# Four conditioned transformer layers: linear attention, MLPs, rotary and biased softmax attention

A Trainium2 kernel in raw Bass, and a series of changes to it. Each change is traced through the code, then its result is given.

The kernel keeps the activations in SBUF as 128 features by 512 tokens for two batches and gives each engine one program, ordered by counted semaphores. The tensor queue writes eight PSUM banks; the scalar engine takes exponentials, logarithms and copies, the vector engine does sums, maxima and scaling, GpSimd adds biases, and the sync queue loads weights and stages split queries and keys through DRAM. Softmax attention runs over 8 groups of 16 score blocks: `score` fills a ring of banks, the scalar engine writes `prob`, and `values` accumulates into bank 6 or 7 some steps later, as `back` sets. The first attention subtracts row maxima; the second picks at run time, by `flag`, between that program and a bounded one that multiplies the exponentials by exponentiated biases. In the bounded program `turn_sums`, `invert`, `spread` and `normalise` divide each group's output by its row sums.

## The inputs

The reference program's inputs, by name, type and shape:

~~~text
x: float32 [2, 512, 128]
cond_1024: float32 [2, 128]
fside_1x1xSxS_0: float32 [1, 1, 512, 512]
L0_cond_norm_g: float32 [128]
L0_cond_norm_b: float32 [128]
L0_cond_Wq: float32 [128, 128]
L0_cond_bq: float32 [128]
L0_cond_Wk: float32 [128, 128]
L0_cond_bk: float32 [128]
L0_cond_Wv: float32 [128, 128]
L0_cond_bv: float32 [128]
L0_cond_emb_W: float32 [128, 256]
L0_cond_emb_b: float32 [256]
L0_cond_sn_g: float32 [128]
L0_cond_sn_b: float32 [128]
L0_cond_out_W: float32 [128, 128]
L0_cond_out_b: float32 [128]
L1_cond_ada_w: float32 [128, 768]
L1_cond_ada_b: float32 [768]
L1_cond_ssm_w1: float32 [128, 128]
L1_cond_ssm_b1: float32 [128]
L1_cond_ssm_w2: float32 [128, 128]
L1_cond_ssm_b2: float32 [128]
L1_cond_ff_w1: float32 [128, 256]
L1_cond_ff_b1: float32 [256]
L1_cond_ff_w2: float32 [256, 128]
L1_cond_ff_b2: float32 [128]
L2_cond_norm1_g: float32 [128]
L2_cond_norm1_b: float32 [128]
L2_cond_Wq: float32 [128, 128]
L2_cond_Wk: float32 [128, 128]
L2_cond_Wv: float32 [128, 128]
L2_cond_Wo: float32 [128, 128]
L2_cond_norm2_g: float32 [128]
L2_cond_norm2_b: float32 [128]
L2_cond_W1: float32 [128, 512]
L2_cond_W2: float32 [512, 128]
L2_cond_ada_W: float32 [128, 768]
L2_cond_ada_b: float32 [768]
L3_cond_qkv_w: float32 [384, 128]
L3_cond_q_bias: float32 [128]
L3_cond_v_bias: float32 [128]
L3_cond_scale_mul: float32 [1, 16, 1, 1]
L3_cond_proj_w: float32 [128, 128]
L3_cond_proj_b: float32 [128]
L3_cond_fc1_w: float32 [512, 128]
L3_cond_fc1_b: float32 [512]
L3_cond_fc2_w: float32 [128, 512]
L3_cond_fc2_b: float32 [128]
L3_cond_ada_w: float32 [768, 128]
L3_cond_ada_b: float32 [768]
~~~

## The kernel

This version passes the check below. Parts that the changes do not touch are left out, as marked.

~~~python
from contextlib import ExitStack
import numpy as np
import concourse.bass as bass
from concourse import mybir
ALU = mybir.AluOpType
ACT = mybir.ActivationFunctionType
AX = mybir.AxisListType
F32 = mybir.dt.float32
F32R = mybir.dt.float32r
P = 128
B, T, H, DH = 2, 512, 16, 8
TT = T // P
HG = 4
NG = B * H // HG
NE = NG * HG * TT
GB = H // HG
SP = 32
ROLES = 4
SHIFT_ROLE = 3
RING = 3
LN_SCALE, ROOT_LN_SCALE = 2.0 ** 16, 2.0 ** 8
NPROB = 16
BOUND, BIAS_RANGE = 60.0, 80.0
BANKS = 3
LAG = 26
LN_EPS = [1e-5, 1e-5, 1e-6, 1e-6, 1e-5, 1e-5, 1e-6, 1e-6]
NLN = len(LN_EPS)
LN_STATE = [0, None, 1, 2, 3, 4, 5, 6]
SHIFTED = (0, 4, 6)
NMOD = 20
NUP = 7
NO_BIAS = (3, 4)
W_LOADS = [
    [("ones", 128), ("center", 128), ("cond", 2), ("scales", 16), ("vec", 100), ("mod0", 256), ("ident", 128), ("blocks", 128), ("l0_q", 128),
     ("l0_k", 128), ("l0_v", 128), ("l0_bq", 128), ("l0_bv", 128), ("l0_o", 128)],
    [("mod", 18 * 128), ("l1_a", 128), ("l1_b", 128), ("l1_c", 256), ("l1_d", 256)],
    [("cos", 512), ("sin", 512), ("qcos", 512), ("qsin", 512), ("l2_q", 128), ("l2_qr", 128), ("l2_k", 128),
     ("l2_kr", 128), ("l2_v", 128), ("l2_o", 512), ("sumsel", HG), ("sumwide", 128), ("l2_a", 512), ("l2_b", 512)],
    [("l3_q", 128), ("l3_k", 128), ("l3_v", 128), ("l3_bv", 128), ("l3_o", 512), ("l3_a", 512), ("l3_b", 512)],
]
NHID = 11
VEC = {}
_at = 0
# ... lines 44 to 47 left out
NVEC = 100
MLPS = [
# ... lines 50 to 54 left out
MLPS_BLOCKS = {m[2]: m[1] for m in MLPS}
def build(nc, xT, loads, bias_q, bias_k, rows_q, rows_k, out):
    ctx = ExitStack()
    with ctx:
        def sb(name, shape, dt=F32):
            return ctx.enter_context(nc.sbuf_tensor(name, shape, dt))
        def sem(name):
            return ctx.enter_context(nc.semaphore(name))
# ... lines 63 to 115 left out
        osb = [sb(f"osb{u}", [P, T]) for u in range(2)]
        inv = [sb(f"inv{u}", [P, TT * HG]) for u in range(2)]
        onorm = hid[:, :, :, :].rearrange("p a b t -> p (a b) t")
        junk = [sb(f"junk{n}", [P, T]) for n in range(2)]
        ctxm = junk[0][:, 0:B * P].rearrange("p (b n) -> p b n", b=B)
        bq_sb = wt["mod"][:, 0:TT * T].rearrange("p (q n) -> p q n", q=TT)
        bk_all = sb("bias_k", [P, TT, T])
        bk_sb = [bk_all[:, t, :] for t in range(TT)]
        qmul = sb("qmul", [P, 3])
        flag = sb("flag", [1, 1], mybir.dt.int32)
        smax = sb("smax", [1, 3])
        bmax = sb("bmax", [P, TT])
        bmin = sb("bmin", [P, TT])
        brange = sb("brange", [P, TT])
        over = sb("over", [P, 1])
        over_all = sb("over_all", [P, 1])
        scratch = {(a, t): nc.dram_tensor(f"split_{t}{a}", [NG * HG * DH, ROLES, T], F32).ap()
                   for a in range(2) for t in "qk"}
        ps = ctx.enter_context(nc.psum_tensor("ps", [P, 8, T], F32))
# ... lines 135 to 141 left out
        s_hbmm, s_hb = sem("hidden_bias_products"), sem("hidden_bias")
        s_m1, s_hid, s_m2 = sem("mlp_first"), sem("mlp_hidden"), sem("mlp_second")
        s_q0, s_k0, s_v0 = sem("l0_q"), sem("l0_k"), sem("l0_v")
        s_qstep, s_qd, s_qe, s_qp = sem("l0_q_steps"), sem("l0_q_shifted"), sem("l0_q_exp"), sem("l0_q_probs")
        s_kstep, s_kb, s_ke = sem("l0_k_steps"), sem("l0_k_shift"), sem("l0_k_exp")
        s_vtok, s_ktT, s_ktok, s_ctx, s_ctxm, s_qTp, s_qT, s_y, s_ysb, s_silh, s_o0 = (
            sem(n) for n in ("l0_v_ready", "l0_k_turned", "l0_k_tokens", "l0_ctx", "l0_ctx_ready", "l0_q_turned",
                             "l0_q_features", "l0_y", "l0_y_ready", "l0_silu", "l0_out"))
        s_rows = sem("rows_written")
        s_ones, s_qmul = sem("ones_rows"), sem("scale_clipped")
        att = []
        for a in range(3):
            att.append({n: sem(f"{n}{a}") for n in (
                "stage0", "stage1", "stage2", "b_raw", "b_exp", "pv", "o_copied", "o_spread",
                "o_norm") + (("bias_exp", "dv_biased", "gp_biased", "o_sum", "o_inv") if a == 2 else
                             ("mrow_in0", "mrow_in1", "a_score", "a_max", "nm_hi", "nm_lo", "m_turned", "m_row", "o_log", "o_rec"))})
            if a == 1:
                att[a]["b_score"] = sem("b_score1")
            if a < 2:
                att[a] |= {n: sem(f"{n}{a}") for n in (
                    "qkv", "rot", "qsum", "hi", "lo", "split_w0", "split_w1", "split_w2", "v_mm", "v_ready", "proj", "t1", "t2", "qf",
                    "nrm", "q_scale", "ln")}
        BOUNDED = 2
        s_flag0, s_over, s_flag, s_bmax, s_bshift, s_bdiag, s_bspread, s_bks = (
# ... lines 166 to 168 left out
        def w(name, a=0, n=P):
            return wt[name][:, a:a + n]
        def prob_of(e):
            return prob[e % NPROB // 2][:, e % 2, :]
        def out_bank(v, i):
            return 6 + i % 2 if v == BOUNDED else 6
        def turn_bank(v, i):
            return 6 + i % 2 if v == BOUNDED else 7
        def v1(name, k=0):
            return vec[:, VEC[name] + k:VEC[name] + k + 1]
        def x_ready(eng, k, b):
            if k == 0:
                eng.wait_ge(ld_x[b], 16)
            else:
                eng.wait_ge(s_x, 2 * (k - 1) + b + 1)
        def loaded(eng, name):
            eng.wait_ge(ld_w[load_of[name]], 16)
        def nth(n, b):
            return 2 * n + b + 1
        def by_bound(eng, program):
            eng.wait_ge(s_flag, 1)
            unbounded = eng.value_load(flag[0:1, 0:1], min_val=0, max_val=1)
            with eng.If(unbounded == 0):
                program(BOUNDED)
            with eng.Else():
                program(1)
        mlp_base, at = [], 0
        for m in MLPS:
            mlp_base.append(at)
            at += 2 * m[1]
        up_of_mlp = {m[6]: n for n, m in enumerate(MLPS)}
        block = ctx.enter_context(nc.Block())
        @block.sync
        def _(sp):
            sp.dma_start(state[0][:, 0, :], xT[:, 0, :]).then_inc(ld_x[0], 16)
            sp.dma_start(tiles[0][:], loads[0]).then_inc(ld_w[0], 16)
            sp.dma_start(state[0][:, 1, :], xT[:, 1, :]).then_inc(ld_x[1], 16)
            for n in range(1, len(W_LOADS)):
                sp.dma_start(tiles[n][:], loads[n]).then_inc(ld_w[n], 16)
            sp.dma_start(bk_all[:], bias_k).then_inc(ld_bk, 16)
            sp.wait_ge(s_modmm, 1)
            sp.dma_start(bq_sb, bias_q).then_inc(ld_bq, 16)
            for a in range(2):
                for t, rows in (("q", rows_q), ("k", rows_k)):
                    sp.dma_start(scratch[a, t][:, SHIFT_ROLE, :], rows).then_inc(s_rows, 16)
            for a in range(2):
                s = att[a]
                def send(piece):
                    b, rows = ((0, slice(0, SP)), (0, slice(SP, P)), (1, slice(0, P)))[piece]
                    count = rows.stop - rows.start
                    done = att[a][f"split_w{piece}"]
                    for t in range(2):
                        dst = scratch[a, "qk"[t]][b * P + rows.start:b * P + rows.stop]
                        sp.wait_ge(att[a]["hi"], 2 * b + t + 1)
                        sp.dma_start((dst[:, 0:2, :], dst[:, 0:3:2, :])[t],
                                     qh[t][rows, b, :].bitcast(F32).unsqueeze(1).to_broadcast([count, 2, T])).then_inc(done, 16)
                        sp.wait_ge(att[a]["lo"], 2 * b + t + 1)
                        sp.dma_start(dst[:, 2 - t, :], ql[t][rows, b, :].bitcast(F32)).then_inc(done, 16)
                def groups(v):
                    s = att[v]
                    def stage(i):
                        if i >= RING:
                            sp.wait_ge(s["b_raw"], 16 * (i - RING + 1))
                        if i in (0, 1, GB):
                            sp.wait_ge(att[a][f"split_w{(0, 1, GB).index(i)}"], 16 * 4)
                        done = s[f"stage{i % RING}"]
                        sp.dma_start(qg[i % RING][:].bitcast(F32),
                                     scratch[a, "q"][i * SP:(i + 1) * SP].rearrange("d r n -> (d r) n")).then_inc(done, 16)
                        for j in range(HG):
                            rows = slice(SP * j, SP * (j + 1))
                            sp.dma_start(kg[i % RING][rows, j, :].bitcast(F32), scratch[a, "k"][(i * HG + j) * DH:(i * HG + j + 1) * DH].rearrange("d r n -> (d r) n")
                                         ).then_inc(done, 16)
                    def stage_m(i):
                        sp.wait_ge(s["m_row"], i + 1)
                        for t in range(2):
                            sp.dma_start(qg[i % RING][SHIFT_ROLE + ROLES * t::SP, :].bitcast(F32),
                                         mrow[i % 2][t * HG:(t + 1) * HG, :].bitcast(F32)).then_inc(s[f"mrow_in{i % 2}"], 16)
                    stage(0)
                    send(1)
                    stage(1)
                    send(2)
                    if v != BOUNDED:
                        stage_m(0)
                    for i in range(NG):
                        if i + 2 < NG:
                            stage(i + 2)
                        if v != BOUNDED and i + 1 < NG:
                            stage_m(i + 1)
                send(0)
                sp.wait_ge(s_rows, 64)
                if a == 0:
                    sp.wait_ge(s_ones, RING)
                    groups(0)
                else:
                    by_bound(sp, groups)
            for b in range(B):
                x_ready(sp, NUP, b)
                sp.dma_start(out[:, b, :], state[NUP % 2][:, b, :]).then_inc(s_out, 16)
            sp.wait_ge(s_out, 16 * B)
        @block.tensor
        def _(pe):
            mm = nc.tensor.matmul
            def center(n, b):
                if LN_STATE[n] is None:
                    pe.wait_ge(s_ysb, b + 1)
                    src = ysb
                else:
                    x_ready(pe, LN_STATE[n], b)
                    src = state[LN_STATE[n] % 2]
                mm(ps[:, b, :], center_w, src[:, b, :], start=True, stop=True).then_inc(s_xc, 1)
            def variance(n, b):
                pe.wait_ge(s_sq, nth(n, b))
                mm(ps[:, 2 + b, :], ones, sq[:, b, :], start=True, stop=True).then_inc(s_var, 1)
            def norm(n):
                for b in range(B):
                    center(n, b)
                for b in range(B):
                    variance(n, b)
            def mlp_first(m, b, j):
# ... lines 288 to 291 left out
                if c >= 4:
                    pe.wait_ge(s_hid, mlp_base[m] + c - 3)
                mm(ps[:, 4 + c % 4, :], w(w1, j * P), xm[:, b, :], start=True, stop=True).then_inc(s_m1, 1)
            def mlp_second(m):
                _, nb, _, w2, _, _, _ = MLPS[m]
# ... lines 297 to 299 left out
                return term
            def branch_and_norm(terms, term, done, n, following=None):
                for j in range(terms):
                    last = term(0, j)
                last.then_inc(done, 1)
                for j in range(terms):
                    if j == 1 and n is not None:
                        center(n, 0)
                    if j == 2 and n is not None:
                        variance(n, 0)
                    last = term(1, j)
                last.then_inc(done, 1)
                if n is None:
                    return
                if terms == 1:
                    center(n, 0)
                if terms == 2:
                    variance(n, 0)
                center(n, 1)
                if terms == 1:
                    variance(n, 0)
                if following is not None:
                    mlp_first(following, 0, 0)
                variance(n, 1)
            def mlp(m, n, begun=0, following=None):
                nb = MLPS[m][1]
                for c in range(begun, 2 * nb):
                    mlp_first(m, c // nb, c % nb)
                branch_and_norm(nb, mlp_second(m), s_m2, n, following)
            def attention(a):
                s = att[a]
                def softmax(v):
                    s = att[v]
                    ring = 2 * BANKS if v == BOUNDED else BANKS
                    def a_block(n):
                        i, qt, j = n // 16, n % 16 // 4, n % 4
                        if n % 16 == 0:
                            pe.wait_ge(s[f"stage{i % RING}"], (1 + HG) * 16 * (i // RING + 1))
                        if n >= BANKS:
                            pe.wait_ge(s["a_max"], n - BANKS + 1)
                        mm(ps[:, BANKS + n % BANKS, :], qg[i % RING][:, qt * P:(qt + 1) * P], kg[i % RING][:, j, :],
                           start=True, stop=True).then_inc(s["a_score"], 1)
                    def turn_max(i):
                        pe.wait_ge(s["nm_lo"], i + 1)
                        if i >= 1:
                            pe.wait_ge(s["m_row"], i)
                        if i >= 3:
                            pe.wait_ge(s["o_log"], i - 2)
                        for qt in range(TT):
                            last = nc.tensor.transpose(ps[0:2 * HG, 7, qt * P:(qt + 1) * P],
                                                       nmx[i % 2][:, qt, :, :].rearrange("p t j -> p (t j)").bitcast(F32),
                                                       ident)
                        last.then_inc(s["m_turned"], 1)
                    def score(e):
                        i, kt, j = e // 16, e % 16 // 4, e % 4
                        if e % 16 == 0:
                            if v == BOUNDED:
                                pe.wait_ge(s[f"stage{i % RING}"], (1 + HG) * 16 * (i // RING + 1))
                            else:
                                pe.wait_ge(s[f"mrow_in{i % 2}"], 32 * (i // 2 + 1))
                        if e >= ring:
                            pe.wait_ge(s["b_exp"], e - ring + 1)
                        mm(ps[:, e % ring, :], kg[i % RING][:, j, kt * P:(kt + 1) * P], qg[i % RING][:],
                           start=True, stop=True).then_inc(s["b_raw"], 1)
                    def values(n):
                        i, kt = n // TT, n % TT
                        if v == BOUNDED:
                            pe.wait_ge(s["dv_biased"], 3 * (n + 1))
                            pe.wait_ge(s["gp_biased"], n + 1)
                        else:
                            pe.wait_ge(s["b_exp"], 4 * n + 4)
                        if kt == 0:
                            pe.wait_ge(att[a]["v_ready"], TT * (1 + i // GB))
                            if v == BOUNDED and i >= 2:
                                pe.wait_ge(s["o_norm"], i - 1)
                            if v != BOUNDED and i >= 1:
                                pe.wait_ge(s["o_copied"], i)
                        for j in range(HG):
                            last = mm(ps[SP * j:SP * (j + 1), out_bank(v, i), :], vx[:, i, kt, j, :], prob_of(4 * n + j),
                                      start=(kt == 0), stop=(kt == TT - 1))
                        last.then_inc(s["pv"], 1)
                    def turn_sums(i):
                        pe.wait_ge(s["o_copied"], i + 1)
                        for qt in range(TT):
                            last = mm(ps[:, turn_bank(v, i), qt * HG:(qt + 1) * HG], osb[i % 2][:, qt * P:(qt + 1) * P], sumsel,
                                      start=True, stop=True)
                        last.then_inc(s["o_sum"], 1)
                    def spread_sums(i):
                        pe.wait_ge(s["o_copied"], i + 1)
                        if i >= 1:
                            pe.wait_ge(s["o_log"], i)
                        pe.wait_ge(s["m_row"], min(i + 3, NG))
                        mm(ps[:, 7, :], wt["sumwide"], osb[i % 2][:], start=True, stop=True).then_inc(s["o_spread"], 1)
                    def spread(i):
                        pe.wait_ge(s["o_inv"], i + 1)
                        for qt in range(TT):
                            for j in range(HG):
                                wide = inv[i % 2][:, qt * HG + j:qt * HG + j + 1].to_broadcast([P, SP])
                                last = mm(ps[SP * j:SP * (j + 1), turn_bank(v, i), qt * P:(qt + 1) * P], wide, ident, start=True, stop=True)
                        last.then_inc(s["o_spread"], 1)
                    pe.wait_ge(att[a]["rot"], (8, 2)[a])
                    pe.wait_ge(att[a]["qf"], 4)
                    pe.wait_ge(att[a]["v_ready"], B * TT)
                    if v != BOUNDED:
                        for n in range(LAG):
                            if n == 20:
                                turn_max(0)
                            a_block(n)
                    back = 13 if v == BOUNDED else ring + 3
                    for e in range(NE + back - 2):
                        i = e // 16
                        if e < NE:
                            score(e)
                        if v != BOUNDED and e + LAG < NE:
                            a_block(e + LAG)
                        if e >= back and (e - back) % 4 == 0:
                            values((e - back) // 4)
                        if v != BOUNDED and e % 16 == 9 and i + 1 < NG:
                            turn_max(i + 1)
                        if v == 0 and e == NE - 8:
                            pe.wait_ge(s_bdiag, TT)
                            mm(ps[:, BANKS, :], ones, diag[:], start=True, stop=True).then_inc(s_bspread, 1)
                            pe.wait_ge(s_flag0, 3)
                            mm(ps[:, BANKS + 1, 0:1], ones, over_all[:], start=True, stop=True).then_inc(s_over, 1)
                        if v != BOUNDED and e % 16 == 13 and 1 <= i < NG:
                            spread_sums(i - 1)
                        if v == BOUNDED and e % 16 == 3 and 2 <= i:
                            turn_sums(i - 2)
                        if v == BOUNDED and e % 16 == 7 and 2 <= i:
                            spread(i - 2)
                    if v == BOUNDED:
                        turn_sums(NG - 1)
                        spread(NG - 1)
                    else:
                        spread_sums(NG - 1)
                    def project(b, g):
                        pe.wait_ge(s["o_norm"], b * GB + g + 1)
                        return mm(ps[:, b, :], w(("l2_o", "l3_o")[a], g * P), onorm[:, b * GB + g, :],
                                  start=(g == 0), stop=(g == GB - 1))
                    branch_and_norm(GB, project, att[a]["proj"], (5, 7)[a], following=(2, 3)[a])
                if a == 0:
                    for b in range(B):
# ... lines 442 to 444 left out
                        for n, name in enumerate(("l2_q", "l2_qr", "l2_k", "l2_kr")):
                            if b:
                                pe.wait_ge(s["rot"], n + 1)
                            mm(ps[:, 4 + n, :], w(name), xm[:, b, :], start=True, stop=True).then_inc(s["qkv"], 1)
                        for t in range(TT):
                            last = mm(ps[:, b, t * P:(t + 1) * P], xm[:, b, t * P:(t + 1) * P], w("l2_v"),
                                      start=True, stop=True)
                        last.then_inc(s["v_mm"], 1)
                else:
                    for b in range(B):
                        pe.wait_ge(s_ln, nth(6, b))
                        for n, name in enumerate(("l3_q", "l3_k")):
                            mm(ps[:, 4 + 2 * b + n, :], w(name), xm[:, b, :], start=True, stop=True).then_inc(s["qkv"], 1)
                        for t in range(TT):
                            last = mm(ps[:, b, t * P:(t + 1) * P], xm[:, b, t * P:(t + 1) * P], w("l3_v"),
                                      start=True, stop=True)
                        last.then_inc(s["v_mm"], 1)
                        for n in range(2 * b, 2 * b + 2):
                            pe.wait_ge(s["t1"], n + 1)
                            if n >= 2:
                                pe.wait_ge(s["t2"], n - 1)
                            mm(ps[:, 2 + n % 2, :], blocks, (xc, sq)[n % 2][:, n // 2, :],
                               start=True, stop=True).then_inc(s["qsum"], 1)
                if a == 0:
                    softmax(0)
                else:
                    by_bound(pe, softmax)
            loaded(pe, "ones")
            pe.wait_ge(s_silc, 1)
            norm(0)
            for b in range(B):
                pe.wait_ge(s_ln, nth(0, b))
                for t in range(TT):
                    last = mm(ps[:, 4 + b, t * P:(t + 1) * P], xm[:, b, t * P:(t + 1) * P], w("l0_q"), start=True, stop=True)
                last.then_inc(s_q0, 1)
                for t in range(TT):
                    last = mm(ps[:, b, t * P:(t + 1) * P], xm[:, b, t * P:(t + 1) * P], w("l0_v"), start=True, stop=True)
                last.then_inc(s_v0, 1)
                mm(ps[:, 2 + b, :], w("l0_k"), xm[:, b, :], start=True, stop=True).then_inc(s_k0, 1)
            for j in range(NMOD):
                if j == 2:
                    loaded(pe, "mod")
                wj = w("mod0", j * P) if j < 2 else w("mod", (j - 2) * P)
                last = mm(ps[:, 7, 2 * j:2 * j + 2], wj, silc[:], start=True, stop=True)
            last.then_inc(s_modmm, 1)
            pe.wait_ge(s_mod, 1)
            for b in range(B):
                pe.wait_ge(s_ke, b + 1)
                for t in range(TT):
                    last = nc.tensor.transpose(ps[:, 6 + b, t * P:(t + 1) * P], ke[:, b, t * P:(t + 1) * P], ident)
                last.then_inc(s_ktT, 1)
            for b in range(B):
                pe.wait_ge(s_ktok, b + 1)
                pe.wait_ge(s_vtok, b + 1)
                for t in range(TT):
                    last = mm(ps[:, b, 0:P], ktok[:, b, t * P:(t + 1) * P], vtok[:, b, t * P:(t + 1) * P],
                              start=(t == 0), stop=(t == TT - 1))
                last.then_inc(s_ctx, 1)
            for b in range(B):
                pe.wait_ge(s_qp, b + 1)
                for t in range(TT):
                    last = nc.tensor.transpose(ps[:, 4 + b, t * P:(t + 1) * P], qp[:, b, t * P:(t + 1) * P], ident)
                last.then_inc(s_qTp, 1)
            for b in range(B):
                pe.wait_ge(s_qT, b + 1)
                pe.wait_ge(s_ctxm, b + 1)
                mm(ps[:, 2 + b, :], ctxm[:, b, :], qT[:, b, :], start=True, stop=True).then_inc(s_y, 1)
            norm(1)
            pe.wait_ge(s_modok, 6)
            for n, _, w1, _, first, _, _ in MLPS:
                loaded(pe, w1)
                for j in range(MLPS_BLOCKS[w1]):
                    c = first + j
                    last = mm(ps[:, 7, 2 * c:2 * c + 2], w(w1, j * P), ln_b[:, n, :], start=True, stop=True)
            last.then_inc(s_hbmm, 1)
            def l0_out(b, _):
                pe.wait_ge(s_silh, b + 1)
                return mm(ps[:, b, :], w("l0_o"), silh[:, b, :], start=True, stop=True)
            branch_and_norm(1, l0_out, s_o0, 2)
            mlp(0, 3)
            mlp(1, 4)
            attention(0)
            mlp(2, 6, begun=1)
            loaded(pe, "l3_q")
            attention(1)
            mlp(3, None, begun=1)
        @block.vector
        def _(dv):
            V = nc.vector
            def norm(n, b):
                dv.wait_ge(s_rstd, nth(n, b))
                dv.wait_ge(s_xc, nth(n, b))
                if n in SHIFTED:
                    V.scalar_tensor_tensor(out=xn[:, b, :], in0=ps[:, b, :], scalar=ln_a[:, n, b:b + 1],
                                           in1=rstd[:, b, :], op0=ALU.mult, op1=ALU.mult).then_inc(s_xnn, 1)
                    dv.wait_ge(s_xnn, nth(SHIFTED.index(n), b))
                    V.tensor_scalar(xm[:, b, :], xn[:, b, :], ln_b[:, n, b:b + 1], None, ALU.add).then_inc(s_ln, 1)
                else:
                    V.scalar_tensor_tensor(out=xm[:, b, :], in0=ps[:, b, :], scalar=ln_a[:, n, b:b + 1],
                                           in1=rstd[:, b, :], op0=ALU.mult, op1=ALU.mult).then_inc(s_ln, 1)
# ... lines 545 to 554 left out
            def update_and_norm(k, ready, base, n):
                for b in range(B):
                    update(k, b, ready, base)
                for b in range(B):
                    if n is not None:
                        norm(n, b)
            def split_pair(s, b, t, src, ready, count):
                dv.wait_ge(ready, count)
                dv.wait_ge(s["hi"], 2 * b + t + 1)
                V.tensor_tensor(ql[t][:, b, :], src, qh[t][:, b, :].bitcast(F32), ALU.subtract).then_inc(s["lo"], 1)
            def attention(a):
                s = att[a]
# ... lines 567 to 610 left out
                def softmax(v):
                    s = att[v]
                    def maximum(n):
# ... lines 614 to 617 left out
                        if v == 0:
                            V.tensor_reduce(dst, bank, AX.X, ALU.max).then_inc(s["a_max"], 1)
                        else:
                            if n >= 2:
# ... lines 622 to 630 left out
                            dv.wait_ge(s["nm_hi"], i + 1)
                            V.scalar_tensor_tensor(out=nmx[i % 2][:, :, 1, :], in0=m, scalar=-1.0,
                                                   in1=nmx[i % 2][:, :, 0, :].bitcast(F32), op0=ALU.mult,
                                                   op1=ALU.subtract).then_inc(s["nm_lo"], 1)
                    def invert(i):
                        dv.wait_ge(s["o_sum"], i + 1)
                        if i >= 2:
                            dv.wait_ge(s["o_spread"], i - 1)
                        V.reciprocal(inv[i % 2][:], ps[:, turn_bank(v, i), 0:TT * HG]).then_inc(s["o_inv"], 1)
                    def normalise(i):
                        if v == BOUNDED:
                            dv.wait_ge(s["o_spread"], i + 1)
                            by = ps[:, turn_bank(v, i), :]
                        else:
                            dv.wait_ge(s["o_rec"], i + 1)
                            by = rstd[:, i % 2, :]
                        V.tensor_tensor(onorm[:, i, :], osb[i % 2][:], by, ALU.mult).then_inc(s["o_norm"], 1)
                    def add_bias(e):
                        bank = ps[:, e % BANKS, :]
                        dv.wait_ge(s["b_raw"], e + 1)
                        V.tensor_tensor(bank, bank, bk_sb[e % 16 // 4], ALU.add).then_inc(s["b_score"], 1)
                    if v != BOUNDED:
                        for n in range(NE):
# ... lines 654 to 670 left out
                    else:
                        for n in range(NE // HG):
                            i, kt = n // TT, n % TT
                            if n == 0:
                                dv.wait_ge(s["bias_exp"], TT)
                            dv.wait_ge(s["b_exp"], 4 * n + 2)
                            pair = prob[4 * n % NPROB // 2]
# ... lines 678 to 720 left out
            dv.wait_ge(ld_w[0], 16)
            V.tensor_reduce(smax[:, 0:1], wt["scales"][0:1, :], AX.X, ALU.max).then_inc(s_flag0, 1)
            dv.wait_ge(s_flag0, 1)
            V.tensor_scalar(smax[:, 1:2], smax[:, 0:1], float(np.log(BOUND)), None, ALU.is_gt).then_inc(s_flag0, 1)
            dv.wait_ge(ld_w[0], 16)
            V.tensor_copy(ln_a[:, 0, :], vec[:, VEC["g"]:VEC["g"] + 2]).then_inc(s_modok, 1)
            V.tensor_copy(ln_b[:, 0, :], vec[:, VEC["b"]:VEC["b"] + 2]).then_inc(s_modok, 1)
            V.tensor_copy(gate[:, 0, :], wt["cond"]).then_inc(s_modok, 1)
            dv.wait_ge(s_modok, 2)
            for b in range(B):
                norm(0, b)
            for b in range(B):
                dv.wait_ge(s_k0, b + 1)
                V.tensor_reduce(kmx[:, b, 0:1], ps[:, 2 + b, :], AX.X, ALU.max).then_inc(s_kstep, 1)
                dv.wait_ge(s_kstep, 2 * b + 1)
                V.tensor_tensor(kmx[:, b, 1:2], kmx[:, b, 0:1], v1("bk"), ALU.add).then_inc(s_kstep, 1)
                dv.wait_ge(s_kstep, 2 * b + 2)
                V.tensor_tensor(kmx[:, b, 2:3], v1("bk"), kmx[:, b, 1:2], ALU.subtract).then_inc(s_kb, 1)
            h8 = "p (h d) -> p h d"
            for b in range(B):
                dv.wait_ge(s_q0, b + 1)
                V.tensor_tensor(qs[:, b, :].rearrange("p (t n) -> p t n", t=TT),
                                ps[:, 4 + b, :].rearrange("p (t n) -> p t n", t=TT),
                                wt["l0_bq"].unsqueeze(1).to_broadcast([P, TT, P]), ALU.add).then_inc(s_qstep, 1)
                dv.wait_ge(s_qstep, 2 * b + 1)
                V.tensor_reduce(qmx[:, b, :], qs[:, b, :].rearrange(h8, d=DH), AX.X, ALU.max).then_inc(s_qstep, 1)
                dv.wait_ge(s_qstep, 2 * b + 2)
                V.tensor_tensor(qd[:, b, :].rearrange(h8, d=DH), qs[:, b, :].rearrange(h8, d=DH),
                                qmx[:, b, :].unsqueeze(2).to_broadcast([P, TT * H, DH]), ALU.subtract).then_inc(s_qd, 1)
            dv.wait_ge(s_modmm, 1)
            V.tensor_tensor(mods[:], ps[:, 7, 0:2 * NMOD].rearrange("p (m b) -> p m b", b=B),
# ... lines 752 to 808 left out
        def _(act):
            A = nc.scalar.activation
            def log_exp_table():
                nc.scalar.preload_act_table_set("natural_log_exp_and_others")
            def norm(n, terms=1):
                log_exp_table()
                def square(b):
                    act.wait_ge(s_xc, nth(n, b))
                    A(sq[:, b, :], ps[:, b, :], ACT.Square).then_inc(s_sq, 1)
                square(0)
                if terms == 1:
                    square(1)
                for b in range(B):
                    if terms > 1 and b == 1:
                        square(1)
                    act.wait_ge(s_var, nth(n, b))
                    A(lnv[:, b, :], ps[:, 2 + b, :], ACT.Ln, bias=v1("eps", n)).then_inc(s_lnv, 1)
                    act.wait_ge(s_lnv, nth(n, b))
                    A(rstd[:, b, :], lnv[:, b, :], ACT.Exp, scale=-0.5).then_inc(s_rstd, 1)
            def mlp(m):
                _, nb, _, _, bias, func, _ = MLPS[m]
                base = mlp_base[m]
                if m == 0:
                    act.wait_ge(s_hb, 1)
                for b in range(B):
                    for j in range(nb):
                        act.wait_ge(s_m1, base + b * nb + j + 1)
                        A(hid[:, j, b, :], ps[:, 4 + (b * nb + j) % 4, :], func,
                          bias=hid_b[:, bias + j, b:b + 1]).then_inc(s_hid, 1)
# ... lines 838 to 869 left out
                def softmax(v):
                    s = att[v]
                    ring = 2 * BANKS if v == BOUNDED else BANKS
                    def m_row(i):
                        act.wait_ge(s["m_turned"], i + 1)
                        if i >= 2:
                            act.wait_ge(s[f"mrow_in{i % 2}"], 32 * (i // 2))
                        A(mrow[i % 2][:], ps[0:2 * HG, 7, :], ACT.Copy).then_inc(s["m_row"], 1)
                    def copy_o(i):
                        act.wait_ge(s["pv"], TT * (i + 1))
                        if i >= 2:
                            act.wait_ge(s["o_norm"], i - 1)
                        A(osb[i % 2][:], ps[:, out_bank(v, i), :], ACT.Copy).then_inc(s["o_copied"], 1)
                    def invert(i):
                        act.wait_ge(s["o_spread"], i + 1)
                        A(lnv[:, i % 2, :], ps[:, 7, :], ACT.Ln).then_inc(s["o_log"], 1)
                        act.wait_ge(s["o_log"], i + 1)
                        if i >= 2:
                            act.wait_ge(s["o_norm"], i - 1)
                        A(rstd[:, i % 2, :], lnv[:, i % 2, :], ACT.Exp, scale=-1.0).then_inc(s["o_rec"], 1)
                    if v != BOUNDED:
                        m_row(0)
                    if v == BOUNDED:
                        for t in range(TT):
                            act.wait_ge(s_bks, t + 1)
                            A(bk_sb[t], bk_sb[t], ACT.Exp).then_inc(s["bias_exp"], 1)
                        for n in range(NE // 2):
                            i, c = n // 8, n % 8
                            act.wait_ge(s["b_raw"], 2 * n + 2)
                            if 2 * n >= NPROB:
                                act.wait_ge(s["pv"], (2 * n - NPROB) // 4 + 1)
                            A(prob[n % (NPROB // 2)][:], ps[:, 2 * n % ring:2 * n % ring + 2, :],
                              ACT.Exp).then_inc(s["b_exp"], 2)
                            if c == 5 and i >= 1:
                                copy_o(i - 1)
                    else:
                        for e in range(NE):
                            i = e // 16
                            if v == 1:
                                act.wait_ge(s["b_score"], e + 1)
                            else:
                                act.wait_ge(s["b_raw"], e + 1)
                            if e >= NPROB:
                                act.wait_ge(s["pv"], (e - NPROB) // 4 + 1)
                            A(prob_of(e), ps[:, e % ring, :], ACT.Exp).then_inc(s["b_exp"], 1)
                            if e % 16 == 4 and i >= 1:
                                copy_o(i - 1)
                            if e % 16 == 8 and i + 1 < NG:
                                m_row(i + 1)
                            if e % 16 == 13 and i >= 1:
                                invert(i - 1)
                    copy_o(NG - 1)
                    if v != BOUNDED:
                        invert(NG - 1)
# ... lines 924 to 961 left out
        def _(gp):
            G = nc.gpsimd
            for u in range(RING):
                G.memset(kg[u][:].bitcast(F32), 0.0).then_inc(s_ones, 1)
            G.memset(vx[:, :, :, :, DH:DH + 1], 1.0).then_inc(s_ones, 1)
            G.memset(vx[:, :, :, :, DH + 1:SP], 0.0).then_inc(s_ones, 1)
            gp.wait_ge(ld_w[0], 16)
            G.tensor_scalar(qmul[:, 0:1], v1("scale"), float(np.log(100.0)), None, ALU.min).then_inc(s_qmul, 1)
            def biased(k):
                for b in range(B):
                    x_ready(gp, k, b)
                    G.tensor_scalar(state_b[:, b, :], state[k % 2][:, b, :], gate_b[:, k, b:b + 1], None,
                                    ALU.add).then_inc(s_xb, 1)
            def attention(a):
                s = att[a]
                def softmax(v):
                    s = att[v]
                    if v == BOUNDED:
                        gp.wait_ge(s["bias_exp"], TT)
                        for n in range(NE // HG):
                            i, kt = n // TT, n % TT
                            gp.wait_ge(s["b_exp"], 4 * n + 4)
                            G.tensor_tensor(prob_of(4 * n + 3), prob_of(4 * n + 3), bk_sb[kt],
                                            ALU.mult).then_inc(s["gp_biased"], 1)
                if a == 1:
                    by_bound(gp, softmax)
            gp.wait_ge(s_modok, 6)
            biased(0)
            biased(1)
            biased(2)
            attention(0)
            biased(5)
            attention(1)
            biased(6)
def kernel(**inputs):
# ... lines 997 to 1004 left out
    def blocked(w):
        return w.reshape(-1, P, w.shape[1]).transpose(1, 0, 2).reshape(P, -1)
# ... lines 1007 to 1011 left out
    cos, sin = np.tile(cos, (H, 1)), np.tile(sin, (H, 1))
# ... lines 1013 to 1025 left out
    def twice(cols):
        return np.stack([c for c in cols for _ in range(B)], 1)
    vec = np.zeros((P, NVEC), f)
    def put(name, cols):
        cols = cols.reshape(P, -1)
        vec[:, VEC[name]:VEC[name] + cols.shape[1]] = cols
# ... lines 1032 to 1036 left out
    put("eps", np.tile(np.array(LN_EPS, f), (P, 1)))
# ... lines 1038 to 1041 left out
    put("scale", np.repeat(d["L3_cond_scale_mul"].reshape(H), DH))
    def wide(row):
        return np.tile(row[None], (P, 1))
    blk = np.kron(np.eye(H, dtype=f), np.ones((DH, DH), f))
    sel = np.zeros((P, HG), f)
    for j in range(HG):
        sel[SP * j + DH, j] = 1
    qkv = d["L3_cond_qkv_w"].T
    parts = {
        "ones": np.full((P, P), 1.0 / P, f), "center": np.eye(P, dtype=f) - f(1.0 / P), "cond": d["cond_1024"].T, "scales": wide(d["L3_cond_scale_mul"].reshape(H)), "vec": vec, "mod0": mod[:, 0:2].reshape(P, -1),
        "mod": mod[:, 2:].reshape(P, -1), "ident": np.eye(P, dtype=f), "blocks": blk, "sumsel": sel, "sumwide": np.repeat(sel, SP, 1),
        "l0_q": d["L0_cond_Wq"], "l0_k": d["L0_cond_Wk"], "l0_v": d["L0_cond_Wv"], "l0_bq": wide(d["L0_cond_bq"]),
        "l0_bv": wide(d["L0_cond_bv"]), "l0_o": d["L0_cond_out_W"],
        "l1_a": d["L1_cond_ssm_w1"], "l1_b": d["L1_cond_ssm_w2"], "l1_c": d["L1_cond_ff_w1"], "l1_d": blocked(d["L1_cond_ff_w2"]),
        "cos": cos, "sin": sin, "qcos": cos * root, "qsin": sin * root,
        "l2_q": d["L2_cond_Wq"], "l2_qr": d["L2_cond_Wq"][:, turn], "l2_k": d["L2_cond_Wk"], "l2_kr": d["L2_cond_Wk"][:, turn],
        "l2_v": d["L2_cond_Wv"], "l2_o": strips(d["L2_cond_Wo"]), "l2_a": d["L2_cond_W1"], "l2_b": blocked(d["L2_cond_W2"]),
        "l3_q": qkv[:, :P], "l3_k": qkv[:, P:2 * P], "l3_v": qkv[:, 2 * P:], "l3_bv": wide(d["L3_cond_v_bias"]),
        "l3_o": strips(d["L3_cond_proj_w"].T), "l3_a": d["L3_cond_fc1_w"].T, "l3_b": blocked(d["L3_cond_fc2_w"].T),
# ... lines 1061 to 1068 left out
    arrays["rows_k"] = np.tile((np.arange(DH) < 2).astype(f)[None, :, None], (NG * HG, 1, T)).reshape(-1, T)
    nc = bacc.Bacc("TRN2", target_bir_lowering=False, num_devices=1)
    ap = {n: nc.dram_tensor(n, a.shape, F32, kind="ExternalInput").ap() for n, a in arrays.items()}
    out = nc.dram_tensor("outT", [P, B, T], F32, kind="ExternalOutput").ap()
# ... lines 1073 to 1077 left out
~~~

## The check

Each version is built for the chip and then run in the instruction-level simulator with its race detector on. The run must end, and the outputs must be finite and agree with the reference within bounds. A version can fail by a data race (a PSUM bank conflict among them), a semaphore race, a deadlock, NaN or inf, wrong values, a read of memory that it has not written, or a refusal by the build. The simulator fills memory that was never written with NaN and refuses most reads of bytes that still belong to an earlier tile.

## Change 1, to the kernel above

~~~diff
--- before.py
+++ after.py
@@ -19,6 +19,7 @@
 SHIFT_ROLE = 3
 RING = 3
 LN_SCALE, ROOT_LN_SCALE = 2.0 ** 16, 2.0 ** 8
+WARM = (8, 5, 4)
 NPROB = 16
 BOUND, BIAS_RANGE = 60.0, 80.0
 BANKS = 3
@@ -31,7 +32,8 @@
 NUP = 7
 NO_BIAS = (3, 4)
 W_LOADS = [
-    [("ones", 128), ("center", 128), ("cond", 2), ("scales", 16), ("vec", 100), ("mod0", 256), ("ident", 128), ("blocks", 128), ("l0_q", 128),
+    [("ones", 128), ("center", 128), ("cond", 2), ("scales", 16), ("vec", 100)],
+    [("mod0", 256), ("ident", 128), ("blocks", 128), ("l0_q", 128),
      ("l0_k", 128), ("l0_v", 128), ("l0_bq", 128), ("l0_bv", 128), ("l0_o", 128)],
     [("mod", 18 * 128), ("l1_a", 128), ("l1_b", 128), ("l1_c", 256), ("l1_d", 256)],
     [("cos", 512), ("sin", 512), ("qcos", 512), ("qsin", 512), ("l2_q", 128), ("l2_qr", 128), ("l2_k", 128),
@@ -122,6 +124,7 @@
         bk_all = sb("bias_k", [P, TT, T])
         bk_sb = [bk_all[:, t, :] for t in range(TT)]
         qmul = sb("qmul", [P, 3])
+        warm = sb("warm", [P, T], mybir.dt.bfloat16)
         flag = sb("flag", [1, 1], mybir.dt.int32)
         smax = sb("smax", [1, 3])
         bmax = sb("bmax", [P, TT])
@@ -148,6 +151,7 @@
             sem(n) for n in ("l0_v_ready", "l0_k_turned", "l0_k_tokens", "l0_ctx", "l0_ctx_ready", "l0_q_turned",
                              "l0_q_features", "l0_y", "l0_y_ready", "l0_silu", "l0_out"))
         s_rows = sem("rows_written")
+        s_warm = sem("warm_zeros")
         s_ones, s_qmul = sem("ones_rows"), sem("scale_clipped")
         att = []
         for a in range(3):
@@ -268,6 +272,9 @@
         @block.tensor
         def _(pe):
             mm = nc.tensor.matmul
+            def keep_warm(count, bank):
+                for _ in range(count):
+                    mm(ps[:, bank, :], warm[:, 0:P], warm[:], start=True, stop=True)
             def center(n, b):
                 if LN_STATE[n] is None:
                     pe.wait_ge(s_ysb, b + 1)
@@ -405,7 +412,7 @@
                             if n == 20:
                                 turn_max(0)
                             a_block(n)
-                    back = 13 if v == BOUNDED else ring + 3
+                    back = 9 if v == BOUNDED else ring + 3
                     for e in range(NE + back - 2):
                         i = e // 16
                         if e < NE:
@@ -427,6 +434,7 @@
                             turn_sums(i - 2)
                         if v == BOUNDED and e % 16 == 7 and 2 <= i:
                             spread(i - 2)
+                    keep_warm(WARM[2], 5)
                     if v == BOUNDED:
                         turn_sums(NG - 1)
                         spread(NG - 1)
@@ -469,9 +477,12 @@
                     softmax(0)
                 else:
                     by_bound(pe, softmax)
+            pe.wait_ge(s_warm, 1)
+            keep_warm(WARM[0], 7)
             loaded(pe, "ones")
             pe.wait_ge(s_silc, 1)
             norm(0)
+            loaded(pe, "l0_q")
             for b in range(B):
                 pe.wait_ge(s_ln, nth(0, b))
                 for t in range(TT):
@@ -520,6 +531,7 @@
             def l0_out(b, _):
                 pe.wait_ge(s_silh, b + 1)
                 return mm(ps[:, b, :], w("l0_o"), silh[:, b, :], start=True, stop=True)
+            keep_warm(WARM[1], 6)
             branch_and_norm(1, l0_out, s_o0, 2)
             mlp(0, 3)
             mlp(1, 4)
@@ -531,6 +543,7 @@
         @block.vector
         def _(dv):
             V = nc.vector
+            V.memset(warm[:], 0.0).then_inc(s_warm, 1)
             def norm(n, b):
                 dv.wait_ge(s_rstd, nth(n, b))
                 dv.wait_ge(s_xc, nth(n, b))
@@ -729,6 +742,7 @@
             dv.wait_ge(s_modok, 2)
             for b in range(B):
                 norm(0, b)
+            loaded(dv, "l0_bq")
             for b in range(B):
                 dv.wait_ge(s_k0, b + 1)
                 V.tensor_reduce(kmx[:, b, 0:1], ps[:, 2 + b, :], AX.X, ALU.max).then_inc(s_kstep, 1)
~~~

The first load is split in two, zero-operand matmuls from `warm` are added to the tensor queue at three points, and `back` for `BOUNDED` becomes 9. Two things are to be checked: whether the loop over `range(NE + back - 2)` still issues every `turn_sums` and `spread` that `o_sum` and `o_spread` waits count on, and whether every reader of the second tile waits for its load.

`NE` is 128, so with `back = 9` the bounded loop runs `e` from 0 to 134. `values(31)` stands at 9 + 4·31 = 133 and `turn_sums(6)` at 131, both inside. `spread(i - 2)` is issued at 39, 55, 71, 87, 103 and 119, which are `spread(0)` to `spread(5)`; `spread(6)` belongs to 135, outside the range. One `spread(7)` follows the loop. `o_spread` can therefore receive 7 increments, while `normalise(7)` waits for 8.

With `normalise(6)` ahead of `invert(7)` on the vector queue, `normalise(6)` waits for 7 with 6 given. `invert(7)` behind it never raises `o_inv` to 8, and the tensor queue halts in `spread(7)`, which carries the seventh increment. With `invert(7)` ahead, the seventh arrives and `normalise(7)` waits for an eighth. Either way `project(1, 3)` never sees `o_norm` at 8.

The second tile is covered: `loaded(pe, "l0_q")` precedes the first `w("l0_q")`, and `loaded(dv, "l0_bq")` precedes the read of `wt["l0_bq"]`. The bounded branch cannot end.

Verdict: it deadlocks.

Result: the version deadlocked.

~~~text
DeadlockException: Deadlock detected!
simulate(): machine quiescent with 55 timeline(s) still parked — deadlock:
  core 0 I-2052: parked on DeviceAcquire { device: Engine { engine: PE, component: WAIT_STAGE }, role: OTHER, parts: DeviceParts { mask: 65535, mode: 0 } }
  core 0 I-2052: parked on SemWait { wait: SyncWait { sync_type: semaphore, id: 238, ant_name: Some("o_inv2"), wait_mode: sem_ge_imm, wait_value: Some(8), wait_reg: None }, receive_overhead_ns: 29 }
  core 0 I-2053: parked on DeviceAcquire { device: Engine { engine: PE, component: WAIT_STAGE }, role: OTHER, parts: DeviceParts { mask: 65535, mode: 0 } }
  core 0 I-2054: parked on DeviceAcquire { device: Engine { engine: PE, component: WAIT_STAGE }, role: OTHER, parts: DeviceParts { mask: 65535, mode: 0 } }
[cut]
~~~

## Change 2, to the kernel above

~~~diff
--- before.py
+++ after.py
@@ -19,6 +19,7 @@
 SHIFT_ROLE = 3
 RING = 3
 LN_SCALE, ROOT_LN_SCALE = 2.0 ** 16, 2.0 ** 8
+WARM = (8, 0, 4)
 NPROB = 16
 BOUND, BIAS_RANGE = 60.0, 80.0
 BANKS = 3
@@ -31,7 +32,8 @@
 NUP = 7
 NO_BIAS = (3, 4)
 W_LOADS = [
-    [("ones", 128), ("center", 128), ("cond", 2), ("scales", 16), ("vec", 100), ("mod0", 256), ("ident", 128), ("blocks", 128), ("l0_q", 128),
+    [("ones", 128), ("center", 128), ("cond", 2), ("scales", 16), ("vec", 100)],
+    [("mod0", 256), ("ident", 128), ("blocks", 128), ("l0_q", 128),
      ("l0_k", 128), ("l0_v", 128), ("l0_bq", 128), ("l0_bv", 128), ("l0_o", 128)],
     [("mod", 18 * 128), ("l1_a", 128), ("l1_b", 128), ("l1_c", 256), ("l1_d", 256)],
     [("cos", 512), ("sin", 512), ("qcos", 512), ("qsin", 512), ("l2_q", 128), ("l2_qr", 128), ("l2_k", 128),
@@ -122,6 +124,7 @@
         bk_all = sb("bias_k", [P, TT, T])
         bk_sb = [bk_all[:, t, :] for t in range(TT)]
         qmul = sb("qmul", [P, 3])
+        warm = sb("warm", [P, T], mybir.dt.bfloat16)
         flag = sb("flag", [1, 1], mybir.dt.int32)
         smax = sb("smax", [1, 3])
         bmax = sb("bmax", [P, TT])
@@ -148,6 +151,7 @@
             sem(n) for n in ("l0_v_ready", "l0_k_turned", "l0_k_tokens", "l0_ctx", "l0_ctx_ready", "l0_q_turned",
                              "l0_q_features", "l0_y", "l0_y_ready", "l0_silu", "l0_out"))
         s_rows = sem("rows_written")
+        s_warm = sem("warm_zeros")
         s_ones, s_qmul = sem("ones_rows"), sem("scale_clipped")
         att = []
         for a in range(3):
@@ -268,6 +272,9 @@
         @block.tensor
         def _(pe):
             mm = nc.tensor.matmul
+            def keep_warm(count, bank):
+                for _ in range(count):
+                    mm(ps[:, bank, :], warm[:, 0:P], warm[:], start=True, stop=True)
             def center(n, b):
                 if LN_STATE[n] is None:
                     pe.wait_ge(s_ysb, b + 1)
@@ -427,6 +434,7 @@
                             turn_sums(i - 2)
                         if v == BOUNDED and e % 16 == 7 and 2 <= i:
                             spread(i - 2)
+                    keep_warm(WARM[2], 5)
                     if v == BOUNDED:
                         turn_sums(NG - 1)
                         spread(NG - 1)
@@ -469,9 +477,12 @@
                     softmax(0)
                 else:
                     by_bound(pe, softmax)
+            pe.wait_ge(s_warm, 1)
+            keep_warm(WARM[0], 7)
             loaded(pe, "ones")
             pe.wait_ge(s_silc, 1)
             norm(0)
+            loaded(pe, "l0_q")
             for b in range(B):
                 pe.wait_ge(s_ln, nth(0, b))
                 for t in range(TT):
@@ -520,6 +531,7 @@
             def l0_out(b, _):
                 pe.wait_ge(s_silh, b + 1)
                 return mm(ps[:, b, :], w("l0_o"), silh[:, b, :], start=True, stop=True)
+            keep_warm(WARM[1], 6)
             branch_and_norm(1, l0_out, s_o0, 2)
             mlp(0, 3)
             mlp(1, 4)
@@ -531,6 +543,7 @@
         @block.vector
         def _(dv):
             V = nc.vector
+            V.memset(warm[:], 0.0).then_inc(s_warm, 1)
             def norm(n, b):
                 dv.wait_ge(s_rstd, nth(n, b))
                 dv.wait_ge(s_xc, nth(n, b))
@@ -729,6 +742,7 @@
             dv.wait_ge(s_modok, 2)
             for b in range(B):
                 norm(0, b)
+            loaded(dv, "l0_bq")
             for b in range(B):
                 dv.wait_ge(s_k0, b + 1)
                 V.tensor_reduce(kmx[:, b, 0:1], ps[:, 2 + b, :], AX.X, ALU.max).then_inc(s_kstep, 1)
~~~

The first load is split in two, and zero-operand matmuls from `warm` are added to the tensor queue, with counts 8, 0 and 4. Two things are to be checked: whether every engine that reads a weight moved to the second tile is ordered after that load, and whether banks 7 and 5 have no pending reader when `keep_warm` writes them.

The first load now holds `ones`, `center`, `cond`, `scales` and `vec`. `norm(0)` on the tensor queue reads only such weights, behind `loaded(pe, "ones")`. The first use of the second tile is `w("l0_q")`, and `loaded(pe, "l0_q")` stands before it; one DMA fills the tile, so its 16 also covers `mod0`, `ident`, `l0_k` and `l0_o` further down. On the vector queue `loaded(dv, "l0_bq")` precedes `wt["l0_bq"]`. `v1("eps", n)` and `v1("scale")` stay in `vec`.

The eight matmuls into bank 7 open the tensor queue, behind the memset that raises `s_warm`, so that bank holds no result yet to be read.

At the bank 5 call in the bounded program, `values(31)` has waited for `gp_biased` 32, whose producer waited for `b_exp` 128: every exponential has left banks 0 to 5. In the unbounded program bank 5 last holds `a_block(125)`. `turn_max(7)`, at `e` 105, waits for `nm_lo` 8, computed from `m`, the maxima of group 7's blocks 112 to 127. Neither bank has a pending reader.

Verdict: it passes the check.

Result: the version passed the check.

## Change 3, on top of change 2

~~~diff
--- before.py
+++ after.py
@@ -434,7 +434,6 @@
                             turn_sums(i - 2)
                         if v == BOUNDED and e % 16 == 7 and 2 <= i:
                             spread(i - 2)
-                    keep_warm(WARM[2], 5)
                     if v == BOUNDED:
                         turn_sums(NG - 1)
                         spread(NG - 1)
@@ -477,8 +476,6 @@
                     softmax(0)
                 else:
                     by_bound(pe, softmax)
-            pe.wait_ge(s_warm, 1)
-            keep_warm(WARM[0], 7)
             loaded(pe, "ones")
             pe.wait_ge(s_silc, 1)
             norm(0)
@@ -531,7 +528,7 @@
             def l0_out(b, _):
                 pe.wait_ge(s_silh, b + 1)
                 return mm(ps[:, b, :], w("l0_o"), silh[:, b, :], start=True, stop=True)
-            keep_warm(WARM[1], 6)
+            keep_warm(WARM[1], 2)
             branch_and_norm(1, l0_out, s_o0, 2)
             mlp(0, 3)
             mlp(1, 4)
~~~

The first and last `keep_warm` calls and the tensor queue's wait on `s_warm` are removed, and the remaining call names bank 2 instead of 6. Two things are to be checked: whether the call with `WARM[1]` leaves bank 2 intact for its readers, and whether no remaining instruction needs the order that the `s_warm` wait gave.

In the version it starts from, `WARM` is `(8, 0, 4)`, and this diff leaves the tuple alone. `keep_warm(WARM[1], 2)` therefore runs `for _ in range(count)` with `count` 0 and issues no matmul. Bank 2 keeps its old sequence of writers, the `s_y` matmul and then `variance(1, 0)`, and the next write there is still `variance(2, 0)`, behind its `s_sq` wait.

The `s_warm` wait put the vector queue's memset of `warm` before the matmuls that read `warm`. Those reads were in `keep_warm`; two of its calls are gone and the third makes zero trips, so the memset has no reader left to order. It writes `warm` alone and still raises `s_warm` to 1, which now holds nobody up.

The zeros in banks 7 and 5 were not an input either. The 20 modulation matmuls write columns 0 to 39 of bank 7 before `s_modmm`, and `mods` reads exactly `0:2 * NMOD`. `mlp_first` writes all 512 columns of bank 5 with `start=True` before `s_m1` lets the scalar engine read it.

Verdict: it passes the check.

Result: the version passed the check.

## Change 4, on top of change 2

~~~diff
--- before.py
+++ after.py
@@ -19,7 +19,7 @@
 SHIFT_ROLE = 3
 RING = 3
 LN_SCALE, ROOT_LN_SCALE = 2.0 ** 16, 2.0 ** 8
-WARM = (8, 0, 4)
+WARM = (6, 5, 6)
 NPROB = 16
 BOUND, BIAS_RANGE = 60.0, 80.0
 BANKS = 3
@@ -157,7 +157,7 @@
         for a in range(3):
             att.append({n: sem(f"{n}{a}") for n in (
                 "stage0", "stage1", "stage2", "b_raw", "b_exp", "pv", "o_copied", "o_spread",
-                "o_norm") + (("bias_exp", "dv_biased", "gp_biased", "o_sum", "o_inv") if a == 2 else
+                "o_norm") + (("bias_exp", "dv_biased", "gp_biased", "o_sum", "o_inv", "o_wide") if a == 2 else
                              ("mrow_in0", "mrow_in1", "a_score", "a_max", "nm_hi", "nm_lo", "m_turned", "m_row", "o_log", "o_rec"))})
             if a == 1:
                 att[a]["b_score"] = sem("b_score1")
@@ -200,7 +200,6 @@
         for m in MLPS:
             mlp_base.append(at)
             at += 2 * m[1]
-        up_of_mlp = {m[6]: n for n, m in enumerate(MLPS)}
         block = ctx.enter_context(nc.Block())
         @block.sync
         def _(sp):
@@ -225,7 +224,8 @@
                         dst = scratch[a, "qk"[t]][b * P + rows.start:b * P + rows.stop]
                         sp.wait_ge(att[a]["hi"], 2 * b + t + 1)
                         sp.dma_start((dst[:, 0:2, :], dst[:, 0:3:2, :])[t],
-                                     qh[t][rows, b, :].bitcast(F32).unsqueeze(1).to_broadcast([count, 2, T])).then_inc(done, 16)
+                                     qh[t][rows, b, :].bitcast(F32).unsqueeze(1).to_broadcast([count, 2, T])
+                                     ).then_inc(done, 16)
                         sp.wait_ge(att[a]["lo"], 2 * b + t + 1)
                         sp.dma_start(dst[:, 2 - t, :], ql[t][rows, b, :].bitcast(F32)).then_inc(done, 16)
                 def groups(v):
@@ -240,8 +240,9 @@
                                      scratch[a, "q"][i * SP:(i + 1) * SP].rearrange("d r n -> (d r) n")).then_inc(done, 16)
                         for j in range(HG):
                             rows = slice(SP * j, SP * (j + 1))
-                            sp.dma_start(kg[i % RING][rows, j, :].bitcast(F32), scratch[a, "k"][(i * HG + j) * DH:(i * HG + j + 1) * DH].rearrange("d r n -> (d r) n")
-                                         ).then_inc(done, 16)
+                            head = slice((i * HG + j) * DH, (i * HG + j + 1) * DH)
+                            sp.dma_start(kg[i % RING][rows, j, :].bitcast(F32),
+                                         scratch[a, "k"][head].rearrange("d r n -> (d r) n")).then_inc(done, 16)
                     def stage_m(i):
                         sp.wait_ge(s["m_row"], i + 1)
                         for t in range(2):
@@ -398,11 +399,10 @@
                         pe.wait_ge(s["m_row"], min(i + 3, NG))
                         mm(ps[:, 7, :], wt["sumwide"], osb[i % 2][:], start=True, stop=True).then_inc(s["o_spread"], 1)
                     def spread(i):
-                        pe.wait_ge(s["o_inv"], i + 1)
+                        pe.wait_ge(s["o_wide"], i + 1)
                         for qt in range(TT):
-                            for j in range(HG):
-                                wide = inv[i % 2][:, qt * HG + j:qt * HG + j + 1].to_broadcast([P, SP])
-                                last = mm(ps[SP * j:SP * (j + 1), turn_bank(v, i), qt * P:(qt + 1) * P], wide, ident, start=True, stop=True)
+                            last = mm(ps[:, turn_bank(v, i), qt * P:(qt + 1) * P], diag[:, qt * P:(qt + 1) * P], ident,
+                                      start=True, stop=True)
                         last.then_inc(s["o_spread"], 1)
                     pe.wait_ge(att[a]["rot"], (8, 2)[a])
                     pe.wait_ge(att[a]["qf"], 4)
@@ -650,6 +650,11 @@
                         if i >= 2:
                             dv.wait_ge(s["o_spread"], i - 1)
                         V.reciprocal(inv[i % 2][:], ps[:, turn_bank(v, i), 0:TT * HG]).then_inc(s["o_inv"], 1)
+                        dv.wait_ge(s["o_inv"], i + 1)
+                        if i >= 1:
+                            dv.wait_ge(s["o_spread"], i)
+                        V.tensor_copy(diag[:].rearrange("p (c n) -> p c n", n=SP),
+                                      inv[i % 2][:].unsqueeze(2).to_broadcast([P, TT * HG, SP])).then_inc(s["o_wide"], 1)
                     def normalise(i):
                         if v == BOUNDED:
                             dv.wait_ge(s["o_spread"], i + 1)
@@ -1062,7 +1067,9 @@
         sel[SP * j + DH, j] = 1
     qkv = d["L3_cond_qkv_w"].T
     parts = {
-        "ones": np.full((P, P), 1.0 / P, f), "center": np.eye(P, dtype=f) - f(1.0 / P), "cond": d["cond_1024"].T, "scales": wide(d["L3_cond_scale_mul"].reshape(H)), "vec": vec, "mod0": mod[:, 0:2].reshape(P, -1),
+        "ones": np.full((P, P), 1.0 / P, f),
+        "center": np.eye(P, dtype=f) - f(1.0 / P), "cond": d["cond_1024"].T, "scales": wide(d["L3_cond_scale_mul"].reshape(H)),
+        "vec": vec, "mod0": mod[:, 0:2].reshape(P, -1),
         "mod": mod[:, 2:].reshape(P, -1), "ident": np.eye(P, dtype=f), "blocks": blk, "sumsel": sel, "sumwide": np.repeat(sel, SP, 1),
         "l0_q": d["L0_cond_Wq"], "l0_k": d["L0_cond_Wk"], "l0_v": d["L0_cond_Wv"], "l0_bq": wide(d["L0_cond_bq"]),
         "l0_bv": wide(d["L0_cond_bv"]), "l0_o": d["L0_cond_out_W"],
~~~

The vector engine now widens `inv` into `diag` and signals `o_wide`, `spread` uses `diag` in four full-width matmuls, `WARM` changes, and unused-looking text is tidied. Two things are to be checked: whether each write of `diag` follows its last reader and the added `o_spread` wait can always be met, and whether `diag`'s columns give each bank partition the reciprocal the old `wide` operand gave.

`diag` was last read by the matmul into `ps[:, BANKS, :]`, at `e` 120 of `softmax(0)`. `invert(0)` waits for `o_sum` 1, raised by a later matmul, and the Trainium skill's TensorE page has matmuls complete in program order. For `i >= 1` the copy waits for `o_spread` to reach `i`, so `spread(i - 1)` has read `diag`. That call stands at `e` = 16i + 23, ahead of `turn_sums(i)` (at 16i + 35, or behind the loop for group 7), which `invert(i)` already waits for; its own `o_wide` wait needs only `invert(i - 1)`. No circle forms.

The copy gives `diag` 16 runs of 32 columns, run c repeating `inv` column c. Column qt·128 + m lies in run 4·qt + m // 32. Against `ident`, output partition m, column n becomes `inv[n, 4·qt + m // 32]`; the old `wide` put `inv[n, qt * HG + j]` on partitions 32j to 32j + 31. These are equal.

The five matmuls now issued into bank 6 follow `pe.wait_ge(s_ktok, b + 1)`, so the turned keys have been copied out.

Verdict: it passes the check.

Result: the version passed the check.
